# The expert phase rewritten as a three-stage software pipeline over one shared tile table and one output scratch

A Trainium2 kernel in raw Bass, reviewed for correctness before it was run.

## The reference

~~~python
import numpy as np
import jax
import jax.numpy as jnp
def _softmax(x, axis=-1):
    return jax.nn.softmax(x, axis=axis)
def _gelu(x):
    return jax.nn.gelu(x, approximate=True)
def _silu(x):
    return jax.nn.silu(x)
def _sigmoid(x):
    return jax.nn.sigmoid(x)
def _layernorm(x, axis=-1, eps=1e-05):
    m = jnp.mean(x, axis=axis, keepdims=True)
    v = jnp.var(x, axis=axis, keepdims=True)
    return (x - m) / jnp.sqrt(v + eps)
def _scatter_add(tgt, idx, src, axis=0):
    return tgt.at[idx].add(src)
def _segment_sum(src, seg, n):
    return jax.ops.segment_sum(src, seg, n)
kernel_name = 'mk_sandwich_d1_jaxref_r4_3f0395'
def setup_inputs(seed: int=0):
    np.random.seed(seed)
    _w = jnp.asarray
    def _L0_attn_setup():
        import jax, jax.numpy as jnp
        import numpy as np
        D_MODEL = 256
        N_HEADS = 16
        D_HEAD = D_MODEL // N_HEADS
        SCALE = 1.0 / np.sqrt(D_HEAD).astype(np.float32)
        def _feature_map(x):
            return jax.nn.elu(x) + 1.0
        key = jax.random.key(seed)
        ks = jax.random.split(key, 7)
        b, s = (4, 512)
        w = 1.0 / np.sqrt(D_MODEL).astype(np.float32)
        return {'x': jax.random.normal(ks[0], (b, s, D_MODEL), dtype=jnp.float32), 'Wq': jax.random.normal(ks[1], (D_MODEL, D_MODEL), dtype=jnp.float32) * w, 'Wk': jax.random.normal(ks[2], (D_MODEL, D_MODEL), dtype=jnp.float32) * w, 'Wv': jax.random.normal(ks[3], (D_MODEL, D_MODEL), dtype=jnp.float32) * w, 'Wo': jax.random.normal(ks[4], (D_MODEL, D_MODEL), dtype=jnp.float32) * w, 'Wg': jax.random.normal(ks[5], (N_HEADS, D_MODEL), dtype=jnp.float32) * w, 'bg': jax.random.normal(ks[6], (N_HEADS,), dtype=jnp.float32) * 0.02}
    _L0_attn_in = _L0_attn_setup()
    def _L0_ffn_setup():
        import jax, jax.numpy as jnp
        import numpy as np
        EXPERTS = 8
        TOP_K = 2
        def swiglu(x, w1, w2, w3):
            h = x @ w1
            return h * jax.nn.sigmoid(h) * (x @ w2) @ w3
        key = jax.random.key(seed)
        ks = jax.random.split(key, 9)
        B, S, D = (4, 512, 256)
        H = 2 * D
        s = 0.02
        x = jax.random.normal(ks[0], (B, S, D), dtype=jnp.float32)
        gate_w = jax.random.normal(ks[1], (D, EXPERTS), dtype=jnp.float32) * s
        ew1 = jax.random.normal(ks[2], (EXPERTS, D, H), dtype=jnp.float32) * s
        ew2 = jax.random.normal(ks[3], (EXPERTS, D, H), dtype=jnp.float32) * s
        ew3 = jax.random.normal(ks[4], (EXPERTS, H, D), dtype=jnp.float32) * s
        sw1 = jax.random.normal(ks[5], (D, H), dtype=jnp.float32) * s
        sw2 = jax.random.normal(ks[6], (D, H), dtype=jnp.float32) * s
        sw3 = jax.random.normal(ks[7], (H, D), dtype=jnp.float32) * s
        return {'x': x, 'gate_w': gate_w, 'ew1': ew1, 'ew2': ew2, 'ew3': ew3, 'sw1': sw1, 'sw2': sw2, 'sw3': sw3}
    _L0_ffn_in = _L0_ffn_setup()
    _d = {'L0_attn_x': _L0_attn_in['x'], 'L0_attn_Wq': _L0_attn_in['Wq'], 'L0_attn_Wk': _L0_attn_in['Wk'], 'L0_attn_Wv': _L0_attn_in['Wv'], 'L0_attn_Wo': _L0_attn_in['Wo'], 'L0_attn_Wg': _L0_attn_in['Wg'], 'L0_attn_bg': _L0_attn_in['bg'], 'L0_ffn_gate_w': _L0_ffn_in['gate_w'], 'L0_ffn_ew1': _L0_ffn_in['ew1'], 'L0_ffn_ew2': _L0_ffn_in['ew2'], 'L0_ffn_ew3': _L0_ffn_in['ew3'], 'L0_ffn_sw1': _L0_ffn_in['sw1'], 'L0_ffn_sw2': _L0_ffn_in['sw2'], 'L0_ffn_sw3': _L0_ffn_in['sw3']}
    _x0 = _d['L0_attn_x']
    _d['L0_attn_x'] = jax.random.normal(jax.random.fold_in(jax.random.key(seed), 1), (2, 2048, 256), dtype=_x0.dtype)
    del _x0
    return _d
def reference(L0_attn_x, L0_attn_Wq, L0_attn_Wk, L0_attn_Wv, L0_attn_Wo, L0_attn_Wg, L0_attn_bg, L0_ffn_gate_w, L0_ffn_ew1, L0_ffn_ew2, L0_ffn_ew3, L0_ffn_sw1, L0_ffn_sw2, L0_ffn_sw3):
    def _L0_attn_ref(x, Wq, Wk, Wv, Wo, Wg, bg):
        import jax, jax.numpy as jnp
        import numpy as np
        D_MODEL = 256
        N_HEADS = 16
        D_HEAD = D_MODEL // N_HEADS
        SCALE = 1.0 / np.sqrt(D_HEAD).astype(np.float32)
        def _feature_map(x):
            return jax.nn.elu(x) + 1.0
        b, s, _ = x.shape
        q = (x @ Wq.T).reshape(b, s, N_HEADS, D_HEAD)
        k = (x @ Wk.T).reshape(b, s, N_HEADS, D_HEAD)
        v = (x @ Wv.T).reshape(b, s, N_HEADS, D_HEAD)
        q = _feature_map(q * SCALE)
        k = _feature_map(k)
        gate = jax.nn.sigmoid(x @ Wg.T + bg)
        qt = jnp.moveaxis(q, 1, 0)
        kt = jnp.moveaxis(k, 1, 0)
        vt = jnp.moveaxis(v, 1, 0)
        gt = jnp.moveaxis(gate, 1, 0)
        S0 = jnp.zeros((b, N_HEADS, D_HEAD, D_HEAD), dtype=x.dtype)
        def step(S, inp):
            q_t, k_t, v_t, g_t = inp
            S = g_t[:, :, None, None] * S + k_t[..., :, None] * v_t[..., None, :]
            y_t = jnp.einsum('bhi,bhij->bhj', q_t, S)
            return (S, y_t)
        _, ys = jax.lax.scan(step, S0, (qt, kt, vt, gt))
        y = jnp.moveaxis(ys, 0, 1).reshape(b, s, D_MODEL)
        return y @ Wo.T
    def _L0_ffn_ref(x, gate_w, ew1, ew2, ew3, sw1, sw2, sw3):
        import jax, jax.numpy as jnp
        import numpy as np
        EXPERTS = 8
        TOP_K = 2
        def swiglu(x, w1, w2, w3):
            h = x @ w1
            return h * jax.nn.sigmoid(h) * (x @ w2) @ w3
        B, S, D = x.shape
        gate_out = x @ gate_w
        top_v, top_i = jax.lax.top_k(gate_out, TOP_K)
        masked = jnp.full_like(gate_out, -1e+20)
        bi = jnp.arange(B)[:, None, None]
        si = jnp.arange(S)[None, :, None]
        masked = masked.at[bi, si, top_i].set(top_v)
        probs = jax.nn.softmax(masked, axis=-1)
        chosen = jnp.zeros_like(gate_out, dtype=bool).at[bi, si, top_i].set(True)
        w = jnp.where(chosen, probs, 0.0)
        def one_expert(w1, w2, w3, we):
            return swiglu(x, w1, w2, w3) * we[..., None]
        out = jax.vmap(one_expert, in_axes=(0, 0, 0, 2))(ew1, ew2, ew3, w).sum(0)
        out = out + swiglu(x, sw1, sw2, sw3)
        return out
    x = L0_attn_x
    x = x + _layernorm(_L0_attn_ref(_layernorm(x, axis=-1), L0_attn_Wq, L0_attn_Wk, L0_attn_Wv, L0_attn_Wo, L0_attn_Wg, L0_attn_bg), axis=-1)
    x = x + _layernorm(_L0_ffn_ref(_layernorm(x, axis=-1), L0_ffn_gate_w, L0_ffn_ew1, L0_ffn_ew2, L0_ffn_ew3, L0_ffn_sw1, L0_ffn_sw2, L0_ffn_sw3), axis=-1)
    return x
_drawn_inputs = setup_inputs
def setup_inputs(seed=0):
    import zlib
    import numpy as np
    out = dict(_drawn_inputs(seed))
    spreads = {}
    factors = {'L0_attn_bg': 2.829}
    for name, (base, spread) in spreads.items():
        noise = np.random.default_rng([zlib.crc32(name.encode()), seed]).standard_normal(out[name].shape)
        drawn = base * np.exp(spread * noise) if base else spread * noise
        out[name] = jnp.asarray(drawn.astype(out[name].dtype))
    for name, factor in factors.items():
        out[name] = (out[name] * factor).astype(out[name].dtype)
    return out
~~~

## The kernel before

This version passed the check below.

Parts that the change does not touch are left out, as marked.

~~~python
from contextlib import ExitStack
import concourse.bass as bass
from concourse import mybir
ALU = mybir.AluOpType
ACT = mybir.ActivationFunctionType
F32 = mybir.dt.float32
F16 = mybir.dt.float16
BF16 = mybir.dt.bfloat16
U32 = mybir.dt.uint32
I32 = mybir.dt.int32
AX_X = mybir.AxisListType.X
RMAX = bass.bass_isa.ReduceOp.max
EPS = 1e-5
class Step:
    def __init__(self, half, side):
        self.half, self.side = half, side
    @staticmethod
    def of(i):
        return Step(i // 2, i % 2)
    def __add__(self, d):
        q = self.side + d
        return Step(self.half + q // 2, q % 2)
    @property
    def index(self):
        return self.half * 2 + self.side
    @property
    def fixed(self):
        return isinstance(self.half, int)
def due(eng, sem, per, step, k):
    n = step.index * per + k
    if step.fixed and n <= 0:
        return
    eng.wait_ge(sem, n)
def due_dma(eng, sems, step, n=1):
    if step.fixed and step.half < 0:
        return
    eng.wait_ge(sems[step.side], (step.half + 1) * (16 * n))
def sandwich_kernel(nc, x, Wq, Wk, Wv, Wo, Wg, bg, gate_w, ew1, ew2, ew3, sw1, sw2, sw3, out):
    P = 128
    B, SEQ, D = x.shape
    HEADS = Wg.shape[0]
    DH = D // HEADS
    SCALE = float(DH) ** -0.5
    KC = D // P
    GH = P // DH
    GR = HEADS // GH
    SETH = 4
    NS = B * HEADS // SETH
    C = SEQ // P
    TOK = B * SEQ
    E = gate_w.shape[1]
    TOPK = 2
    H = ew1.shape[2]
    HC = H // P
    NE = E + 1
    HEAD = 6
    MW = KC * H
    CAP = TOK + P
    SHARED = E * CAP
    ROWS = SHARED + TOK
    ST = TOK // P
    RT = TOPK * TOK // P + E
    VW = 3 * DH
    assert (B, GR, KC, TOPK) == (2, 2, 2, 2) and C % 2 == 0 and HC * D == MW and RT % 2 == 0
    ctx = ExitStack()
    with ctx:
        def sem(name):
            return ctx.enter_context(nc.semaphore(name))
        def sb(name, shape, dt=F32):
            return ctx.enter_context(nc.sbuf_tensor(name, shape, dt))
        xs_d = nc.dram_tensor("xs_scratch", [ROWS, D], F32).ap()
        ysh_d = nc.dram_tensor("ysh_scratch", [TOK, D], F32).ap()
        yr_d = nc.dram_tensor("yr_scratch", [RT * P, D], F32).ap()
        x1_d = nc.dram_tensor("x1_scratch", [TOK, D], F32).ap()
        bank = [ctx.enter_context(nc.psum_tensor(f"bank{n}", [P, 512], F32)) for n in range(8)]
        W = sb("W", [P, NE, 3, MW])
        W16 = W[:].rearrange("p e m n -> p (e m n)").bitcast(F16).rearrange(
            "p (e m s n) -> p e m s n", e=NE, m=3, s=2)
        ident = sb("ident", [P, P])
        half_neg = sb("half_neg", [P, 2])
        wts_all = sb("wts_all", [P, C, B, TOPK])
        pos_all = sb("pos_all", [P, C, B * TOPK], U32)
        wmax = sb("wmax", [P, 2, NE])
        w_scale = sb("w_scale", [P, 3, NE])
        tab = sb("tab", [1, 2, RT], I32)
        choice_all = sb("choice_all", [P, C, B * TOPK])
        place_all = sb("place_all", [P, C, B * TOPK])
        iota8 = sb("iota8", [P, E])
        capoff = sb("capoff", [P, E])
        rowid = sb("rowid", [P, 1])
        total = sb("total", [P, E])
        pad_row = sb("pad_row", [P, E], U32)
        zrow = sb("zrow", [P, D])
        tile_f = sb("tile_f", [1, RT])
        te = sb("te", [P, 5, E])
        te_i = sb("te_i", [P, E], I32)
        s_w = [sem(f"s_w_loaded{n}") for n in range(2)]
        s_init = sem("s_init")
# ... lines 99 to 101 left out
        def sa(name, shape, dt=F32):
            return phase_a.enter_context(nc.sbuf_tensor(name, shape, dt))
# ... lines 104 to 181 left out
        posi = [sa(f"posi{n}", [P, B * TOPK], U32) for n in range(2)]
        pA, pG, pY, pU, X0, X1 = bank[0:2], bank[2:4], bank[4], bank[5], bank[6], bank[7]
        names = ("wraw_loaded wT_done wT_ready xn_stats rstd1_ready xn_ready xT_done xnT_ready q_done rq_ready"
                 " eq_ready qT_ready k_done rk_ready ek_ready kT_ready g_done eg_ready g1_ready gT_ready ghi_ready"
                 " gpool gparts_ready gam_ready qg_ready qbd_ready v_done v_ready ktok_done gbc_done decay_ready"
                 " A_done probs_ready kd_ready PV_done U_done um_ready state_ready yT_ready o_done o_stats"
                 " rstdo_ready ln_ready x1_ready x1_stats rstd2_ready xn2_ready xn2T_done xn2T_ready gate_done"
                 " top_ready ew_ready chosen_ready prefix_done pos_ready wts_ready csum_ready pool_chain").split()
        S = {n: sem(n) for n in names}
        CONSTANTS = 24
        x_loaded = [sem(f"x_loaded{n}") for n in range(2)]
        xr_loaded = [sem(f"xr_loaded{n}") for n in range(2)]
        x1_stored = [sem(f"x1_stored{n}") for n in range(2)]
        xs_stored = [sem(f"xs_stored{n}") for n in range(2)]
        scattered = [sem(f"scattered{n}") for n in range(2)]
        s_total = sem("s_total")
        s_totals = sem("s_totals")
        s_pad = sem("s_pad_rows")
        s_padded = sem("s_padded")
        s_wmax = sem("s_wmax")
        s_wall = sem("s_wmax_all")
        s_scale = sem("s_scale")
        s_tab = sem("s_table")
        x_by_step = x.rearrange("b (c p) d -> c p b d", p=P)
        x1_by_step = x1_d.rearrange("(b c p) d -> c p b d", b=B, p=P)
        xs_by_step = xs_d[SHARED:SHARED + TOK, :].rearrange("(b c p) d -> c p b d", b=B, p=P)
        def settle(eng):
            eng.nop(nofuse=True)
        def free2(ap):
            return ap.rearrange("p a b -> p (a b)")
        def free3(ap):
            return ap.rearrange("p a b c -> p (a b c)")
        FIRST, LAST = -1, C
        LOOP = (3, C - 1)
        def run_bodies(eng, body):
            for i in range(FIRST, LOOP[0]):
                body(Step.of(i))
# ... lines 219 to 225 left out
        def sync_a(sp):
# ... lines 227 to 236 left out
            def body(i):
                a1, a3 = i + 1, i + -1
                if has(a1):
                    due(sp, S["xn_ready"], B, a1 + -2, B)
                    sp.dma_start(x_in[a1.side][:, :, :], x_by_step[a1.index]).then_inc(x_loaded[a1.side], 16)
                if has(a3):
                    due(sp, S["x1_ready"], 1, a3 + -2, 1)
                    sp.dma_start(x_res[a3.side][:, :, :], x_by_step[a3.index]).then_inc(xr_loaded[a3.side], 16)
                    due(sp, S["x1_ready"], 1, a3, 1)
                    sp.dma_start(x1_by_step[a3.index], x1[a3.side][:, :, :]).then_inc(x1_stored[a3.side], 16)
                    due(sp, S["xn2_ready"], B, a3, B)
                    sp.dma_start(xs_by_step[a3.index], xn2[a3.side][:, :, :]).then_inc(xs_stored[a3.side], 16)
            run_bodies(sp, body)
        def load_experts(act, first, end):
# ... lines 251 to 255 left out
        def scalar_a(act):
# ... lines 257 to 261 left out
            def feature(i, src, done, r_ready, e_ready, used, dst):
                due(act, S[done], 1, i, 1)
                due(act, S["ek_ready" if done == "q_done" else "eq_ready"], 1,
                    i + -1 if done == "q_done" else i, 1)
                act.activation(rneg[:, :], src[:, :], ACT.Relu, scale=-1.0).then_inc(S[r_ready], 1)
                due(act, S[r_ready], 1, i, 1)
                due(act, S[used], 1, i + -1, 1)
                act.activation(dst[:, :], rneg[:, :], ACT.Exp, scale=-1.0).then_inc(S[e_ready], 1)
            def body(i):
                a1, a2, a3 = i + 1, i, i + -1
                if has(a1):
                    due(act, S["xT_done"], 1, a1, 1)
                    due(act, S["v_done"], 1, a1 + -2, 1)
                    act.activation(free2(xnT[a1.side][:, :, :]), X1[:, :], ACT.Copy).then_inc(S["xnT_ready"], 1)
                    feature(a1, X0, "q_done", "rq_ready", "eq_ready", "qT_ready", ef[0])
                    feature(a1, X1, "k_done", "rk_ready", "ek_ready", "kT_ready", ef[1])
                    due(act, S["g_done"], 1, a1, 1)
                    due(act, S["gT_ready"], 1, a1 + -1, 1)
                    for g in range(GR):
                        act.activation(eg[:, g].rearrange("p b t -> p (b t)"), X0[:, g * B * P:(g + 1) * B * P],
                                       ACT.Exp, bias=nbg[:, g:g + 1], scale=-1.0).then_inc(S["eg_ready"], 1)
                if has(a3):
                    due(act, S["xn2T_done"], 1, a3, 1)
                    due(act, S["gate_done"], 1, a3 + -1, 1)
                    act.activation(free2(xn2T[:, :, :]), X1[:, :], ACT.Copy).then_inc(S["xn2T_ready"], 1)
                if has(a1):
                    due(act, S["v_done"], 1, a1, 1)
# ... lines 289 to 301 left out
                if has(a2):
                    due(act, S["PV_done"], NS, a2, NS)
                    due(act, S["o_done"], 1, a2 + -2, 1)
                    act.activation(free3(yT[a2.side][:, :, :, :]), pY[:, :], ACT.Copy).then_inc(S["yT_ready"], 1)
            run_bodies(act, body)
            act.wait_ge(S["U_done"], C)
            act.wait_ge(S["state_ready"], C * GR * B)
            load_experts(act, HEAD, NE)
        def pool_a(pool):
# ... lines 311 to 326 left out
            link(pool.affine_select(out=sel[:, :, :], in_=sel[:, :, :], compare_op=ALU.is_ge, fill=0.0,
                                    base=0, pattern=[[-DH, GH], [0, P]], channel_multiplier=1))
            link(pool.affine_select(out=sel[:, :, :], in_=sel[:, :, :], compare_op=ALU.is_ge, fill=0.0,
                                    base=2, pattern=[[DH, GH], [0, P]], channel_multiplier=-1))
            for dst, low in ((hmask[:, :], 0), (tmp8[:, 0], 1), (tmp8[:, 1], 2)):
                link(pool.memset(dst, 1.0))
                link(pool.affine_select(out=dst, in_=dst, compare_op=ALU.is_ge, fill=0.0,
                                        base=-low, pattern=[[-DH, GH]], channel_multiplier=1))
                link(pool.affine_select(out=dst, in_=dst, compare_op=ALU.is_ge, fill=0.0,
                                        base=DH - 1, pattern=[[DH, GH]], channel_multiplier=-1))
            link(pool.iota(iota8[:, :], pattern=[[1, E]], base=0, channel_multiplier=0,
                           allow_small_or_imprecise_dtypes=True))
            link(pool.iota(capoff[:, :], pattern=[[CAP, E]], base=0, channel_multiplier=0,
                           allow_small_or_imprecise_dtypes=True))
            link(pool.iota(rowid[:, :], pattern=[[0, 1]], base=0, channel_multiplier=1,
                           allow_small_or_imprecise_dtypes=True))
            link(pool.iota(tile_f[:, :], pattern=[[1, RT]], base=0, channel_multiplier=0,
                           allow_small_or_imprecise_dtypes=True))
            link(pool.memset(zrow[:, :], 0.0))
            assert made[0] == CONSTANTS
            def rstd(dst, mv, col, per, i, stats, ready, used):
                due(pool, S[stats], B, i, B)
                settle(pool)
                pool.tensor_scalar(ve[:, col, :], mv[:, :, 1], EPS, None, ALU.add).then_inc(S["pool_chain"], 1)
                due(pool, S["pool_chain"], 3, i, per)
                due(pool, S[used], B, i + -1, B)
                pool.tensor_tensor(dst[:, :], ve[:, col, :], half_neg[:, 0:B], ALU.pow).then_inc(S[ready], 1)
            def block_diagonal(i, b):
                due(pool, S["qT_ready"], 1, i, 1)
# ... lines 356 to 361 left out
            def body(i):
# ... lines 363 to 393 left out
                if has(a1):
# ... lines 395 to 400 left out
                    pool.tensor_tensor(free3(gr1[:, :, :, :]), free3(gT[:, :, :, :]), free3(gt1[:, :, :, :]),
                                       ALU.subtract).then_inc(S["gpool"], 1)
                    due(pool, S["gpool"], 4, a1, 2)
                    due(pool, S["gbc_done"], NS, a1 + -2, NS)
# ... lines 405 to 442 left out
        def tensor_a(pe):
            mm = nc.tensor.matmul
            pe.wait_ge(s_init, CONSTANTS)
            pe.wait_ge(S["wraw_loaded"], 16 * (5 + 2 * HEADS))
            for n in range(5):
# ... lines 448 to 453 left out
            pe.wait_ge(s_vinit, 5)
            def project(i, n, dst, done):
                for g in range(GR):
                    for k in range(KC):
# ... lines 458 to 610 left out
        def scales(link, dve, first, end):
            V = nc.vector
# ... lines 613 to 619 left out
            link(V.tensor_tensor(w_scale[:, 2, at], w_scale[:, 0, at], w_scale[:, 0, at], ALU.mult))
            V.tensor_tensor(w_scale[:, 2, at], w_scale[:, 2, at], w_scale[:, 0, at], ALU.mult).then_inc(s_scale, 1)
        def vector_a(dve):
            V = nc.vector
# ... lines 624 to 626 left out
            for n in range(2):
                V.memset(vp[n][:, :, :, :], 0.0)
                V.memset(gparts[n][:, :, :, :], 0.0)
            dve.wait_ge(s_init, CONSTANTS)
            V.tensor_reduce(part_mask[:, :], tmp8[:, :, :], AX_X, ALU.add).then_inc(s_vinit, 1)
            dve.wait_ge(S["wraw_loaded"], 16 * (5 + 2 * HEADS))
# ... lines 633 to 672 left out
            def body(i):
# ... lines 674 to 750 left out
                if A3:
# ... lines 752 to 762 left out
                    due(dve, S["ew_ready"], 1, a3 + -1, 1)
                    V.tensor_tensor(dv[:, :], mx[:, :, 1], mx[:, :, 0], ALU.subtract).then_inc(S["top_ready"], 1)
                    due(dve, t, 4 + 3 * B, a3, 1 + 2 * B)
                    V.tensor_copy(mif[:, :, :], mi[:, :, :]).then_inc(t, 1)
# ... lines 767 to 781 left out
                if A3:
# ... lines 783 to 787 left out
                    due(dve, c, 3, a3, 2)
                    V.tensor_copy(wts_all[:, bass.ds(a3.index, 1), :, 0], wtmp[:, 1, :].unsqueeze(1)).then_inc(c, 1)
                    V.tensor_tensor(wts_all[:, bass.ds(a3.index, 1), :, 1], wtmp[:, 1, :].unsqueeze(1),
                                    ew[:, :].unsqueeze(1), ALU.mult).then_inc(S["wts_ready"], 1)
                if A2:
                    weigh(a2, 7)
                if A3:
# ... lines 795 to 797 left out
                    N = 3 + B * TOPK
# ... lines 799 to 810 left out
                    due_dma(dve, scattered, a3 + -2, B * TOPK)
                    V.tensor_copy(place_all[:, bass.ds(a3.index, 1), :], posf[:, :].unsqueeze(1)).then_inc(c, 1)
                    V.tensor_copy(choice_all[:, bass.ds(a3.index, 1), :].rearrange("p c (b k) -> p (c b) k", b=B),
                                  mif[:, :, 0:TOPK]).then_inc(c, 1)
# ... lines 815 to 840 left out
            link(V.tensor_tensor(slot[:, 0, :], total[:, :], capoff[:, :], ALU.add))
            link(V.tensor_scalar(slot[:, 1, :], slot[:, 0, :], rowid[:, :], None, ALU.add))
            V.tensor_copy(pad_row[:, :], slot[:, 1, :]).then_inc(s_pad, 1)
            scales(link, dve, 0, HEAD)
            link(V.tensor_scalar(te[:, 0, :], total[:, :], (P - 1) / 2.0, 1.0 / P, ALU.add, ALU.mult))
            link(V.tensor_copy(te_i[:, :], te[:, 0, :]))
            link(V.tensor_copy(te[:, 1, :], te_i[:, :]))
            link(V.memset(te[:, 2, :], 0.0))
            link(V.tensor_tensor_scan(te[:, 3, :], te[:, 1, :], te[:, 2, :], 0.0, ALU.add, ALU.add))
            link(V.tensor_tensor(te[:, 2, :], te[:, 3, :], te[:, 1, :], ALU.subtract))
            link(V.scalar_tensor_tensor(te[:, 4, :], te[:, 2, :], float(P), capoff[:, :], ALU.mult, ALU.subtract))
            n_all = C * B * TOPK
            link(V.tensor_tensor(found[:, :, :], choice_all[:, :, :].rearrange("p c n -> p (c n)").unsqueeze(2)
                                 .broadcast_to([P, n_all, E]),
                                 iota8[:, :].unsqueeze(1).broadcast_to([P, n_all, E]), ALU.is_equal))
            link(V.tensor_tensor(found[:, :, :], found[:, :, :],
                                 te[:, 4, :].unsqueeze(1).broadcast_to([P, n_all, E]), ALU.mult))
            link(V.tensor_reduce(choice_all[:, :, :].rearrange("p c n -> p (c n)"), found[:, :, :], AX_X, ALU.add))
            link(V.tensor_tensor(place_all[:, :, :], place_all[:, :, :], choice_all[:, :, :], ALU.add))
            link(V.tensor_copy(pos_all[:, :, :], place_all[:, :, :]))
            end, tiles = te[0:1, 3, :], te[0:1, 1, :]
            link(V.tensor_tensor(tg[:, 0], tile_f[:, :].unsqueeze(2).broadcast_to([1, RT, E]),
                                 end.unsqueeze(1).broadcast_to([1, RT, E]), ALU.is_ge))
            link(V.tensor_reduce(tb[:, 0, :], tg[:, 0], AX_X, ALU.add))
            link(V.tensor_tensor(tg[:, 1], tg[:, 0], tiles.unsqueeze(1).broadcast_to([1, RT, E]), ALU.mult))
            link(V.tensor_reduce(tb[:, 1, :], tg[:, 1], AX_X, ALU.add))
            link(V.tensor_tensor(tb[:, 2, :], tile_f[:, :], tb[:, 1, :], ALU.subtract))
            link(V.tensor_scalar(tb[:, 3, :], tb[:, 0, :], float(CAP), None, ALU.mult))
            link(V.scalar_tensor_tensor(tb[:, 4, :], tb[:, 2, :], float(P), tb[:, 3, :], ALU.mult, ALU.add))
            link(V.tensor_scalar(tb[:, 5, :], tb[:, 0, :], float(E), None, ALU.is_lt))
            link(V.tensor_tensor(tb[:, 6, :], tb[:, 4, :], tb[:, 5, :], ALU.mult))
            link(V.tensor_scalar(tb[:, 0, :], tb[:, 0, :], 1.0, None, ALU.add))
            link(V.tensor_tensor(tb[:, 0, :], tb[:, 0, :], tb[:, 5, :], ALU.mult))
            link(V.tensor_copy(tab[:, 0, :], tb[:, 0, :]))
            V.tensor_copy(tab[:, 1, :], tb[:, 6, :]).then_inc(s_tab, 1)
        phase_a.close()
        phase_b = ExitStack()
        def sc(name, shape, dt=F32):
            return phase_b.enter_context(nc.sbuf_tensor(name, shape, dt))
        wtmp_b = [sc(f"wtmp_b{n}", [P, MW]) for n in range(2)]
        wtmp_p = sc("wtmp_p", [P, 3, MW])
        xt = [sc(f"xt{n}", [P, D]) for n in range(2)]
        xh = [sc(f"xh{n}", [P, KC, P], F16) for n in range(2)]
        xl = [sc(f"xl{n}", [P, KC, P], F16) for n in range(2)]
        sl = [sc(f"sl{n}", [P, H]) for n in range(2)]
        gg = [sc(f"gg{n}", [P, H]) for n in range(2)]
        gh = [sc(f"gh{n}", [P, HC, P], F16) for n in range(2)]
        gl = [sc(f"gl{n}", [P, HC, P], F16) for n in range(2)]
        yo = [sc(f"yo{n}", [P, D]) for n in range(2)]
        gi = sc("gi", [P, B * TOPK], U32)
        ya = [[sc(f"ya{b}{k}", [P, D]) for k in range(TOPK)] for b in range(B)]
        ysh = [sc(f"ysh{b}", [P, D]) for b in range(B)]
        x1c = [sc(f"x1c{b}", [P, D]) for b in range(B)]
        cmb = [sc(f"cmb{b}", [P, D]) for b in range(B)]
        lnc = [sc(f"lnc{b}", [P, D]) for b in range(B)]
        oc = [sc(f"oc{b}", [P, D]) for b in range(B)]
        stc = sc("stc", [P, B, 6])
        mvc = sc("mvc", [P, B, 2])
        vec = sc("vec", [P, B])
        rsc = sc("rsc", [P, B])
        pT, pH1, pH2, pGT, pYB = bank[0], bank[1:3], bank[3:5], bank[5], bank[6:8]
        NT = ST + RT
        namesB = ("late_chain pool_split experts_split w_scaled w_high w_low xtT_done xh_ready xl_ready h1_done h2_done silu_ready gg_ready ggT_done"
                  " gh_ready gl_ready y_done yo_ready").split()
        T = {n: sem("b_" + n) for n in namesB}
        xt_loaded = [sem(f"xt_loaded{n}") for n in range(2)]
        yo_stored = [sem(f"yo_stored{n}") for n in range(2)]
        HOOK = ST // 4
        def run_tiles(eng, body, midway=None, before_routed=None):
            body(Step.of(0), None)
            body(Step.of(1), None)
            with eng.Fori(1, HOOK) as j:
                body(Step(j, 0), None)
                body(Step(j, 1), None)
            if midway:
                midway()
            with eng.Fori(HOOK, ST // 2) as j:
                body(Step(j, 0), None)
                body(Step(j, 1), None)
            if before_routed:
                before_routed()
            eng.wait_ge(s_tab, 1)
            with eng.Fori(ST // 2, NT // 2) as j:
                body(Step(j, 0), (j - ST // 2) * 2)
                body(Step(j, 1), (j - ST // 2) * 2 + 1)
        def entry(eng, row, col, most):
            return eng.value_load(tab[0:1, row, bass.ds(col, 1)], min_val=0, max_val=most)
        def sync_b(sp):
            for n in range(2):
                sp.wait_ge(xs_stored[n], 16 * C // 2)
                sp.wait_ge(x1_stored[n], 16 * C // 2)
                sp.wait_ge(scattered[n], 16 * B * TOPK * C // 2)
            sp.wait_ge(s_padded, 16 * E)
            def body(t, col):
                row = t.index * P + SHARED if col is None else entry(sp, 1, col, E * CAP - P)
                due(sp, T["xtT_done"], 1, t + -2, 1)
                sp.dma_start(xt[t.side][:, :], xs_d[bass.ds(row, P), :]).then_inc(xt_loaded[t.side], 16)
            run_tiles(sp, body)
        def tensor_b(pe):
            mm = nc.tensor.matmul
            pe.wait_ge(T["w_low"], 3)
            def turn_x(t):
                due_dma(pe, xt_loaded, t)
                due(pe, T["xh_ready"], 1, t + -1, 1)
                due(pe, T["xl_ready"], 1, t + -1, 1)
                for k in range(KC):
                    last = nc.tensor.transpose(pT[:, k * P:(k + 1) * P], xt[t.side][:, k * P:(k + 1) * P], ident[:, :])
                last.then_inc(T["xtT_done"], 1)
            def hidden(t, e, m, dst, done, used):
                due(pe, T["xh_ready"], 1, t, 1)
                due(pe, T["xl_ready"], 1, t, 1)
                due(pe, T[used], 1, t + -2, 1)
                n = 0
# ... lines 954 to 958 left out
                last.then_inc(T[done], 1)
            def turn_g(t):
                due(pe, T["gg_ready"], 1, t, 1)
                due(pe, T["gh_ready"], 1, t + -1, 1)
                due(pe, T["gl_ready"], 1, t + -1, 1)
                for c in range(HC):
                    last = nc.tensor.transpose(pGT[:, c * P:(c + 1) * P], gg[t.side][:, c * P:(c + 1) * P], ident[:, :])
                last.then_inc(T["ggT_done"], 1)
            def project(t, e):
                due(pe, T["gh_ready"], 1, t, 1)
                due(pe, T["gl_ready"], 1, t, 1)
                due(pe, T["yo_ready"], 1, t + -2, 1)
                n = 0
                for c in range(HC):
                    for a, s in ((gh, 0), (gh, 1), (gl, 0)):
                        last = mm(pYB[t.side][:, 0:D], a[t.side][:, c, :],
                                  W16[:, e, 2, s, c * D:(c + 1) * D], start=(n == 0), stop=(n == 3 * HC - 1))
                        n += 1
                last.then_inc(T["y_done"], 1)
            def body(t, col):
                e = 0 if col is None else bass.ds(entry(pe, 0, col, E), 1)
                turn_x(t)
                hidden(t, e, 0, pH1, "h1_done", "silu_ready")
                hidden(t, e, 1, pH2, "h2_done", "gg_ready")
                turn_g(t)
                project(t, e)
            run_tiles(pe, body, before_routed=lambda: pe.wait_ge(T["experts_split"], E))
        def scalar_b(act):
            for m in range(3):
                act.wait_ge(T["w_scaled"], m + 1)
                act.activation(W16[:, 0, m, 0, :], wtmp_b[m % 2][:, :], ACT.Copy).then_inc(T["w_high"], 1)
            def body(t, col):
                e = slice(0, 1) if col is None else bass.ds(entry(act, 0, col, E), 1)
                due(act, T["xtT_done"], 1, t, 1)
                due(act, T["h2_done"], 1, t + -2, 1)
                act.activation(xh[t.side][:, :, :].rearrange("p k t -> p (k t)"), pT[:, 0:D], ACT.Copy)\
                   .then_inc(T["xh_ready"], 1)
                due(act, T["h1_done"], 1, t, 1)
                due(act, T["gg_ready"], 1, t + -2, 1)
                act.activation(sl[t.side][:, :], pH1[t.side][:, :], ACT.Silu, scale=w_scale[:, 0, e])\
                   .then_inc(T["silu_ready"], 1)
                due(act, T["ggT_done"], 1, t, 1)
                due(act, T["y_done"], 1, t + -2, 1)
                act.activation(gh[t.side][:, :, :].rearrange("p c t -> p (c t)"), pGT[:, :], ACT.Copy)\
                   .then_inc(T["gh_ready"], 1)
                due(act, T["yo_ready"], 1, t, 1)
                y_rows = ysh_d[bass.ds(t.index * P, P), :] if col is None else yr_d[bass.ds(col * P, P), :]
                act.dma_start(y_rows, yo[t.side][:, :]).then_inc(yo_stored[t.side], 16)
            act.wait_ge(s_scale, 1)
            run_tiles(act, body)
        def vector_b(dve):
            V = nc.vector
            dve.wait_ge(s_scale, 1)
            for m in range(3):
                V.tensor_scalar(wtmp_b[m % 2][:, :], W[:, 0, m, :], w_scale[:, 1, 0:1], None, ALU.mult)\
                 .then_inc(T["w_scaled"], 1)
                dve.wait_ge(T["w_high"], m + 1)
                dve.wait_ge(T["w_scaled"], m + 1)
                V.tensor_tensor(W16[:, 0, m, 1, :], wtmp_b[m % 2][:, :], W16[:, 0, m, 0, :], ALU.subtract)\
                 .then_inc(T["w_low"], 1)
            n = [0]
            def link(ins):
                n[0] += 1
                ins.then_inc(T["late_chain"], 1)
                dve.wait_ge(T["late_chain"], n[0])
            def late_scale():
                largest(HEAD, NE)
                scales(link, dve, HEAD, NE)
            def body(t, col):
                e = slice(0, 1) if col is None else bass.ds(entry(dve, 0, col, E), 1)
                due(dve, T["xh_ready"], 1, t, 1)
                due(dve, T["h2_done"], 1, t + -2, 1)
                V.tensor_tensor(xl[t.side][:, :, :].rearrange("p k t -> p (k t)"), pT[:, 0:D],
                                xh[t.side][:, :, :].rearrange("p k t -> p (k t)"), ALU.subtract)\
                 .then_inc(T["xl_ready"], 1)
                due(dve, T["silu_ready"], 1, t, 1)
                due(dve, T["h2_done"], 1, t, 1)
                due(dve, T["ggT_done"], 1, t + -2, 1)
                V.scalar_tensor_tensor(gg[t.side][:, :], sl[t.side][:, :], w_scale[:, 1, e], pH2[t.side][:, :],
                                       ALU.mult, ALU.mult).then_inc(T["gg_ready"], 1)
                due(dve, T["gh_ready"], 1, t, 1)
                due(dve, T["y_done"], 1, t + -2, 1)
                V.tensor_tensor(gl[t.side][:, :, :].rearrange("p c t -> p (c t)"), pGT[:, :],
                                gh[t.side][:, :, :].rearrange("p c t -> p (c t)"), ALU.subtract)\
                 .then_inc(T["gl_ready"], 1)
                due(dve, T["y_done"], 1, t, 1)
                due_dma(dve, yo_stored, t + -2)
                V.tensor_scalar(yo[t.side][:, :], pYB[t.side][:, 0:D], w_scale[:, 2, e], None, ALU.mult)\
                 .then_inc(T["yo_ready"], 1)
            run_tiles(dve, body, midway=late_scale)
        def pool_b(pool):
            def split(e):
                whole = W[:, e].rearrange("p m n -> p (m n)")
                if e > 1:
                    pool.wait_ge(T["experts_split"], e - 1)
                pool.tensor_tensor(wtmp_p[:, :, :].rearrange("p m n -> p (m n)"), whole,
                                   w_scale[:, 1, e:e + 1].broadcast_to([P, 3 * MW]), ALU.mult).then_inc(T["pool_split"], 1)
                pool.wait_ge(T["pool_split"], 2 * e - 1)
                settle(pool)
                pool.tensor_copy(W16[:, e, :, 0, :], wtmp_p[:, :, :]).then_inc(T["pool_split"], 1)
                pool.wait_ge(T["pool_split"], 2 * e)
                pool.tensor_tensor(W16[:, e, :, 1, :], wtmp_p[:, :, :], W16[:, e, :, 0, :], ALU.subtract)\
                    .then_inc(T["experts_split"], 1)
            pool.wait_ge(s_scale, 1)
# ... lines 1063 to 1070 left out
        U = {n: sem("c_" + n) for n in namesC}
# ... lines 1072 to 1075 left out
        out_rows = out.rearrange("b s d -> (b s) d")
        def turns(eng, body):
            body(0)
            with eng.Fori(1, C) as c:
                body(c)
        def due_c(eng, sem_, per, c, k):
            if isinstance(c, int) and c * per + k <= 0:
                return
            eng.wait_ge(sem_, c * per + k)
        def sync_c(sp):
            for n in range(2):
                sp.wait_ge(yo_stored[n], 16 * NT // 2)
            def body(c):
                for b in range(B):
                    due_c(sp, U["mix1"], B, c - 1, b + 1)
                    sp.dma_start(ysh[b][:, :], ysh_d[bass.ds(c * P + b * SEQ, P), :]).then_inc(ysh_loaded[b], 16)
                    due_c(sp, U["oc_ready"], B, c - 1, b + 1)
                    sp.dma_start(x1c[b][:, :], x1_d[bass.ds(c * P + b * SEQ, P), :]).then_inc(x1_loaded[b], 16)
                for b in range(B):
                    due_c(sp, U["oc_ready"], B, c, b + 1)
                    sp.dma_start(out_rows[bass.ds(c * P + b * SEQ, P), :], oc[b][:, :]).then_inc(out_stored[b], 16)
            turns(sp, body)
            for b in range(B):
                sp.wait_ge(out_stored[b], 16 * C)
        def pool_c(pool):
            for n in range(2):
                pool.wait_ge(yo_stored[n], 16 * NT // 2)
            def body(c):
                due_c(pool, U["gi_ready"], 1, c, 1)
                for b in range(B):
                    due_c(pool, U["mix2"], B, c - 1, b + 1)
                    for k in range(TOPK):
                        settle(pool)
                        pool.indirect_dma_start(ya[b][k][:, :], None, yr_d[:, :], bass.IndirectOffsetOnAxis(
                            ap=gi[:, b * TOPK + k:b * TOPK + k + 1], axis=0)).then_inc(ya_loaded[b], 16)
                due_c(pool, U["stats_ready"], B, c, B)
                settle(pool)
                pool.tensor_scalar(vec[:, :], mvc[:, :, 1], EPS, None, ALU.add).then_inc(U["vare"], 1)
                due_c(pool, U["vare"], 1, c, 1)
                due_c(pool, U["lnc_ready"], B, c - 1, B)
                pool.tensor_tensor(rsc[:, :], vec[:, :], half_neg[:, 0:B], ALU.pow).then_inc(U["rstd_ready"], 1)
                for b in range(B):
                    due_c(pool, U["lnc_ready"], B, c, b + 1)
# ... lines 1119 to 1122 left out
        def vector_c(dve):
            V = nc.vector
            def body(c):
                for b in range(B):
                    due_c(dve, ya_loaded[b], 16 * TOPK, c - 1, 16 * TOPK)
                V.tensor_copy(gi[:, :].unsqueeze(1), pos_all[:, bass.ds(c, 1), :]).then_inc(U["gi_ready"], 1)
                for b in range(B):
                    due_c(dve, ya_loaded[b], 16 * TOPK, c, 16 * TOPK)
                    due_c(dve, ysh_loaded[b], 16, c, 16)
                    due_c(dve, U["lnc_ready"], B, c - 1, b + 1)
                    V.scalar_tensor_tensor(cmb[b][:, :], ya[b][0][:, :], wts_all[:, bass.ds(c, 1), b, 0],
                                           ysh[b][:, :], ALU.mult, ALU.add).then_inc(U["mix1"], 1)
                    due_c(dve, U["mix1"], B, c, b + 1)
                    V.scalar_tensor_tensor(cmb[b][:, :], ya[b][1][:, :], wts_all[:, bass.ds(c, 1), b, 1],
# ... lines 1137 to 1144 left out
                for b in range(B):
                    due_c(dve, U["stats_ready"], B, c, b + 1)
                    due_c(dve, U["oc_ready"], B, c - 1, b + 1)
                    V.tensor_scalar(lnc[b][:, :], cmb[b][:, :], mvc[:, b, 0:1], rsc[:, b:b + 1],
                                    ALU.subtract, ALU.mult).then_inc(U["lnc_ready"], 1)
            turns(dve, body)
        phase_b.close()
# ... lines 1152 to 1175 left out
_INS = ['L0_attn_x', 'L0_attn_Wq', 'L0_attn_Wk', 'L0_attn_Wv', 'L0_attn_Wo', 'L0_attn_Wg', 'L0_attn_bg',
        'L0_ffn_gate_w', 'L0_ffn_ew1', 'L0_ffn_ew2', 'L0_ffn_ew3', 'L0_ffn_sw1', 'L0_ffn_sw2', 'L0_ffn_sw3']
_OUTS = [((2, 2048, 256), 'float32')]
def kernel(**inputs):
# ... lines 1180 to 1185 left out
    for name in _INS:
        a = _np.ascontiguousarray(inputs[name])
        arrays[f"in_{name}_dram"] = a
        args.append(nc.dram_tensor(f"in_{name}_dram", a.shape, _mybir.dt.from_np(a.dtype), kind="ExternalInput").ap())
    for i, (shape, dtype) in enumerate(_OUTS):
        dt = _mybir.dt.from_np(_np.dtype(dtype))
        args.append(nc.dram_tensor(f"out_{i}_dram", shape, dt, kind="ExternalOutput").ap())
# ... lines 1193 to 1196 left out
~~~

## The change

The feed-forward phase treats shared and routed tiles uniformly. A 104-entry table gives each tile its expert and source row, and one DRAM scratch `ys_d` holds every tile's output. Each engine's body is skewed so that the transpose of tile t+1, the hidden matmuls of tile t and the output projection of tile t-1 overlap. The sync engine prefetches two tiles ahead and also takes over the output stores from the scalar engine. Routed positions move up by `ST` tiles so the gather indexes the merged scratch.

~~~diff
--- before.py
+++ after.py
@@ -60,18 +60,18 @@
     ROWS = SHARED + TOK
     ST = TOK // P
     RT = TOPK * TOK // P + E
     VW = 3 * DH
+    NT = ST + RT
     assert (B, GR, KC, TOPK) == (2, 2, 2, 2) and C % 2 == 0 and HC * D == MW and RT % 2 == 0
     ctx = ExitStack()
     with ctx:
         def sem(name):
             return ctx.enter_context(nc.semaphore(name))
         def sb(name, shape, dt=F32):
             return ctx.enter_context(nc.sbuf_tensor(name, shape, dt))
         xs_d = nc.dram_tensor("xs_scratch", [ROWS, D], F32).ap()
-        ysh_d = nc.dram_tensor("ysh_scratch", [TOK, D], F32).ap()
-        yr_d = nc.dram_tensor("yr_scratch", [RT * P, D], F32).ap()
+        ys_d = nc.dram_tensor("ys_scratch", [NT * P, D], F32).ap()
         x1_d = nc.dram_tensor("x1_scratch", [TOK, D], F32).ap()
         bank = [ctx.enter_context(nc.psum_tensor(f"bank{n}", [P, 512], F32)) for n in range(8)]
         W = sb("W", [P, NE, 3, MW])
         W16 = W[:].rearrange("p e m n -> p (e m n)").bitcast(F16).rearrange(
@@ -81,9 +81,9 @@
         wts_all = sb("wts_all", [P, C, B, TOPK])
         pos_all = sb("pos_all", [P, C, B * TOPK], U32)
         wmax = sb("wmax", [P, 2, NE])
         w_scale = sb("w_scale", [P, 3, NE])
-        tab = sb("tab", [1, 2, RT], I32)
+        tab = sb("tab", [1, 2, NT], I32)
         choice_all = sb("choice_all", [P, C, B * TOPK])
         place_all = sb("place_all", [P, C, B * TOPK])
         iota8 = sb("iota8", [P, E])
         capoff = sb("capoff", [P, E])
@@ -187,9 +187,9 @@
                  " A_done probs_ready kd_ready PV_done U_done um_ready state_ready yT_ready o_done o_stats"
                  " rstdo_ready ln_ready x1_ready x1_stats rstd2_ready xn2_ready xn2T_done xn2T_ready gate_done"
                  " top_ready ew_ready chosen_ready prefix_done pos_ready wts_ready csum_ready pool_chain").split()
         S = {n: sem(n) for n in names}
-        CONSTANTS = 24
+        CONSTANTS = 26
         x_loaded = [sem(f"x_loaded{n}") for n in range(2)]
         xr_loaded = [sem(f"xr_loaded{n}") for n in range(2)]
         x1_stored = [sem(f"x1_stored{n}") for n in range(2)]
         xs_stored = [sem(f"xs_stored{n}") for n in range(2)]
@@ -342,8 +342,10 @@
                            allow_small_or_imprecise_dtypes=True))
             link(pool.iota(tile_f[:, :], pattern=[[1, RT]], base=0, channel_multiplier=0,
                            allow_small_or_imprecise_dtypes=True))
             link(pool.memset(zrow[:, :], 0.0))
+            link(pool.memset(tab[:, 0, 0:ST], 0))
+            link(pool.iota(tab[:, 1, 0:ST], pattern=[[P, ST]], base=SHARED, channel_multiplier=0))
             assert made[0] == CONSTANTS
             def rstd(dst, mv, col, per, i, stats, ready, used):
                 due(pool, S[stats], B, i, B)
                 settle(pool)
@@ -846,9 +848,10 @@
             link(V.tensor_copy(te_i[:, :], te[:, 0, :]))
             link(V.tensor_copy(te[:, 1, :], te_i[:, :]))
             link(V.memset(te[:, 2, :], 0.0))
             link(V.tensor_tensor_scan(te[:, 3, :], te[:, 1, :], te[:, 2, :], 0.0, ALU.add, ALU.add))
-            link(V.tensor_tensor(te[:, 2, :], te[:, 3, :], te[:, 1, :], ALU.subtract))
+            link(V.tensor_tensor(te[:, 0, :], te[:, 3, :], te[:, 1, :], ALU.subtract))
+            link(V.tensor_scalar(te[:, 2, :], te[:, 0, :], float(ST), None, ALU.add))
             link(V.scalar_tensor_tensor(te[:, 4, :], te[:, 2, :], float(P), capoff[:, :], ALU.mult, ALU.subtract))
             n_all = C * B * TOPK
             link(V.tensor_tensor(found[:, :, :], choice_all[:, :, :].rearrange("p c n -> p (c n)").unsqueeze(2)
                                  .broadcast_to([P, n_all, E]),
@@ -870,10 +873,10 @@
             link(V.tensor_scalar(tb[:, 5, :], tb[:, 0, :], float(E), None, ALU.is_lt))
             link(V.tensor_tensor(tb[:, 6, :], tb[:, 4, :], tb[:, 5, :], ALU.mult))
             link(V.tensor_scalar(tb[:, 0, :], tb[:, 0, :], 1.0, None, ALU.add))
             link(V.tensor_tensor(tb[:, 0, :], tb[:, 0, :], tb[:, 5, :], ALU.mult))
-            link(V.tensor_copy(tab[:, 0, :], tb[:, 0, :]))
-            V.tensor_copy(tab[:, 1, :], tb[:, 6, :]).then_inc(s_tab, 1)
+            link(V.tensor_copy(tab[:, 0, ST:NT], tb[:, 0, :]))
+            V.tensor_copy(tab[:, 1, ST:NT], tb[:, 6, :]).then_inc(s_tab, 1)
         phase_a.close()
         phase_b = ExitStack()
         def sc(name, shape, dt=F32):
             return phase_b.enter_context(nc.sbuf_tensor(name, shape, dt))
@@ -898,44 +901,56 @@
         mvc = sc("mvc", [P, B, 2])
         vec = sc("vec", [P, B])
         rsc = sc("rsc", [P, B])
         pT, pH1, pH2, pGT, pYB = bank[0], bank[1:3], bank[3:5], bank[5], bank[6:8]
-        NT = ST + RT
         namesB = ("late_chain pool_split experts_split w_scaled w_high w_low xtT_done xh_ready xl_ready h1_done h2_done silu_ready gg_ready ggT_done"
                   " gh_ready gl_ready y_done yo_ready").split()
         T = {n: sem("b_" + n) for n in namesB}
         xt_loaded = [sem(f"xt_loaded{n}") for n in range(2)]
         yo_stored = [sem(f"yo_stored{n}") for n in range(2)]
         HOOK = ST // 4
         def run_tiles(eng, body, midway=None, before_routed=None):
-            body(Step.of(0), None)
-            body(Step.of(1), None)
+            for t in range(-2, 2):
+                body(Step.of(t))
             with eng.Fori(1, HOOK) as j:
-                body(Step(j, 0), None)
-                body(Step(j, 1), None)
+                body(Step(j, 0))
+                body(Step(j, 1))
             if midway:
                 midway()
-            with eng.Fori(HOOK, ST // 2) as j:
-                body(Step(j, 0), None)
-                body(Step(j, 1), None)
+            with eng.Fori(HOOK, ST // 2 - 1) as j:
+                body(Step(j, 0))
+                body(Step(j, 1))
             if before_routed:
                 before_routed()
             eng.wait_ge(s_tab, 1)
-            with eng.Fori(ST // 2, NT // 2) as j:
-                body(Step(j, 0), (j - ST // 2) * 2)
-                body(Step(j, 1), (j - ST // 2) * 2 + 1)
-        def entry(eng, row, col, most):
-            return eng.value_load(tab[0:1, row, bass.ds(col, 1)], min_val=0, max_val=most)
+            with eng.Fori(ST // 2 - 1, NT // 2 - 1) as j:
+                body(Step(j, 0))
+                body(Step(j, 1))
+            for t in range(NT - 2, NT + 1):
+                body(Step.of(t))
+        def is_tile(t):
+            return not t.fixed or 0 <= t.index < NT
+        def entry(eng, row, t, most):
+            return eng.value_load(tab[0:1, row, bass.ds(t.index, 1)], min_val=0, max_val=most)
+        def expert_of(eng, t):
+            if t.fixed and t.index < ST:
+                return bass.ds(0, 1)
+            return bass.ds(entry(eng, 0, t, E), 1)
         def sync_b(sp):
             for n in range(2):
                 sp.wait_ge(xs_stored[n], 16 * C // 2)
                 sp.wait_ge(x1_stored[n], 16 * C // 2)
                 sp.wait_ge(scattered[n], 16 * B * TOPK * C // 2)
             sp.wait_ge(s_padded, 16 * E)
-            def body(t, col):
-                row = t.index * P + SHARED if col is None else entry(sp, 1, col, E * CAP - P)
-                due(sp, T["xtT_done"], 1, t + -2, 1)
-                sp.dma_start(xt[t.side][:, :], xs_d[bass.ds(row, P), :]).then_inc(xt_loaded[t.side], 16)
+            def body(t):
+                if is_tile(t + 2):
+                    due(sp, T["xtT_done"], 1, t, 1)
+                    row = entry(sp, 1, t + 2, SHARED + TOK - P)
+                    sp.dma_start(xt[t.side][:, :], xs_d[bass.ds(row, P), :]).then_inc(xt_loaded[t.side], 16)
+                if is_tile(t + -1):
+                    due(sp, T["yo_ready"], 1, t + -1, 1)
+                    sp.dma_start(ys_d[bass.ds((t + -1).index * P, P), :], yo[1 - t.side][:, :])\
+                      .then_inc(yo_stored[1 - t.side], 16)
             run_tiles(sp, body)
         def tensor_b(pe):
             mm = nc.tensor.matmul
             pe.wait_ge(T["w_low"], 3)
@@ -974,37 +989,44 @@
                         last = mm(pYB[t.side][:, 0:D], a[t.side][:, c, :],
                                   W16[:, e, 2, s, c * D:(c + 1) * D], start=(n == 0), stop=(n == 3 * HC - 1))
                         n += 1
                 last.then_inc(T["y_done"], 1)
-            def body(t, col):
-                e = 0 if col is None else bass.ds(entry(pe, 0, col, E), 1)
-                turn_x(t)
-                hidden(t, e, 0, pH1, "h1_done", "silu_ready")
-                hidden(t, e, 1, pH2, "h2_done", "gg_ready")
-                turn_g(t)
-                project(t, e)
+            def body(t):
+                if is_tile(t + 1):
+                    turn_x(t + 1)
+                if is_tile(t):
+                    e = expert_of(pe, t)
+                    hidden(t, e, 0, pH1, "h1_done", "silu_ready")
+                if is_tile(t + -1):
+                    turn_g(t + -1)
+                if is_tile(t):
+                    hidden(t, e, 1, pH2, "h2_done", "gg_ready")
+                if is_tile(t + -1):
+                    project(t + -1, expert_of(pe, t + -1))
             run_tiles(pe, body, before_routed=lambda: pe.wait_ge(T["experts_split"], E))
         def scalar_b(act):
             for m in range(3):
                 act.wait_ge(T["w_scaled"], m + 1)
                 act.activation(W16[:, 0, m, 0, :], wtmp_b[m % 2][:, :], ACT.Copy).then_inc(T["w_high"], 1)
-            def body(t, col):
-                e = slice(0, 1) if col is None else bass.ds(entry(act, 0, col, E), 1)
-                due(act, T["xtT_done"], 1, t, 1)
-                due(act, T["h2_done"], 1, t + -2, 1)
-                act.activation(xh[t.side][:, :, :].rearrange("p k t -> p (k t)"), pT[:, 0:D], ACT.Copy)\
-                   .then_inc(T["xh_ready"], 1)
-                due(act, T["h1_done"], 1, t, 1)
-                due(act, T["gg_ready"], 1, t + -2, 1)
-                act.activation(sl[t.side][:, :], pH1[t.side][:, :], ACT.Silu, scale=w_scale[:, 0, e])\
-                   .then_inc(T["silu_ready"], 1)
-                due(act, T["ggT_done"], 1, t, 1)
-                due(act, T["y_done"], 1, t + -2, 1)
-                act.activation(gh[t.side][:, :, :].rearrange("p c t -> p (c t)"), pGT[:, :], ACT.Copy)\
-                   .then_inc(T["gh_ready"], 1)
-                due(act, T["yo_ready"], 1, t, 1)
-                y_rows = ysh_d[bass.ds(t.index * P, P), :] if col is None else yr_d[bass.ds(col * P, P), :]
-                act.dma_start(y_rows, yo[t.side][:, :]).then_inc(yo_stored[t.side], 16)
+            def body(t):
+                if is_tile(t + 1):
+                    u = t + 1
+                    due(act, T["xtT_done"], 1, u, 1)
+                    due(act, T["h2_done"], 1, u + -2, 1)
+                    act.activation(xh[u.side][:, :, :].rearrange("p k t -> p (k t)"), pT[:, 0:D], ACT.Copy)\
+                       .then_inc(T["xh_ready"], 1)
+                if is_tile(t + -1):
+                    u = t + -1
+                    due(act, T["ggT_done"], 1, u, 1)
+                    due(act, T["y_done"], 1, u + -2, 1)
+                    act.activation(gh[u.side][:, :, :].rearrange("p c t -> p (c t)"), pGT[:, :], ACT.Copy)\
+                       .then_inc(T["gh_ready"], 1)
+                if is_tile(t):
+                    e = expert_of(act, t)
+                    due(act, T["h1_done"], 1, t, 1)
+                    due(act, T["gg_ready"], 1, t + -2, 1)
+                    act.activation(sl[t.side][:, :], pH1[t.side][:, :], ACT.Silu, scale=w_scale[:, 0, e])\
+                       .then_inc(T["silu_ready"], 1)
             act.wait_ge(s_scale, 1)
             run_tiles(act, body)
         def vector_b(dve):
             V = nc.vector
@@ -1023,29 +1045,37 @@
                 dve.wait_ge(T["late_chain"], n[0])
             def late_scale():
                 largest(HEAD, NE)
                 scales(link, dve, HEAD, NE)
-            def body(t, col):
-                e = slice(0, 1) if col is None else bass.ds(entry(dve, 0, col, E), 1)
-                due(dve, T["xh_ready"], 1, t, 1)
-                due(dve, T["h2_done"], 1, t + -2, 1)
-                V.tensor_tensor(xl[t.side][:, :, :].rearrange("p k t -> p (k t)"), pT[:, 0:D],
-                                xh[t.side][:, :, :].rearrange("p k t -> p (k t)"), ALU.subtract)\
-                 .then_inc(T["xl_ready"], 1)
-                due(dve, T["silu_ready"], 1, t, 1)
-                due(dve, T["h2_done"], 1, t, 1)
-                due(dve, T["ggT_done"], 1, t + -2, 1)
-                V.scalar_tensor_tensor(gg[t.side][:, :], sl[t.side][:, :], w_scale[:, 1, e], pH2[t.side][:, :],
-                                       ALU.mult, ALU.mult).then_inc(T["gg_ready"], 1)
-                due(dve, T["gh_ready"], 1, t, 1)
-                due(dve, T["y_done"], 1, t + -2, 1)
-                V.tensor_tensor(gl[t.side][:, :, :].rearrange("p c t -> p (c t)"), pGT[:, :],
-                                gh[t.side][:, :, :].rearrange("p c t -> p (c t)"), ALU.subtract)\
-                 .then_inc(T["gl_ready"], 1)
-                due(dve, T["y_done"], 1, t, 1)
-                due_dma(dve, yo_stored, t + -2)
-                V.tensor_scalar(yo[t.side][:, :], pYB[t.side][:, 0:D], w_scale[:, 2, e], None, ALU.mult)\
-                 .then_inc(T["yo_ready"], 1)
+            def body(t):
+                if is_tile(t + 1):
+                    u = t + 1
+                    due(dve, T["xh_ready"], 1, u, 1)
+                    due(dve, T["h2_done"], 1, u + -2, 1)
+                    V.tensor_tensor(xl[u.side][:, :, :].rearrange("p k t -> p (k t)"), pT[:, 0:D],
+                                    xh[u.side][:, :, :].rearrange("p k t -> p (k t)"), ALU.subtract)\
+                     .then_inc(T["xl_ready"], 1)
+                if is_tile(t + -1):
+                    u = t + -1
+                    due(dve, T["gh_ready"], 1, u, 1)
+                    due(dve, T["y_done"], 1, u + -2, 1)
+                    V.tensor_tensor(gl[u.side][:, :, :].rearrange("p c t -> p (c t)"), pGT[:, :],
+                                    gh[u.side][:, :, :].rearrange("p c t -> p (c t)"), ALU.subtract)\
+                     .then_inc(T["gl_ready"], 1)
+                if is_tile(t):
+                    e = expert_of(dve, t)
+                    due(dve, T["silu_ready"], 1, t, 1)
+                    due(dve, T["h2_done"], 1, t, 1)
+                    due(dve, T["ggT_done"], 1, t + -2, 1)
+                    V.scalar_tensor_tensor(gg[t.side][:, :], sl[t.side][:, :], w_scale[:, 1, e], pH2[t.side][:, :],
+                                           ALU.mult, ALU.mult).then_inc(T["gg_ready"], 1)
+                if is_tile(t + -1):
+                    u = t + -1
+                    e = expert_of(dve, u)
+                    due(dve, T["y_done"], 1, u, 1)
+                    due_dma(dve, yo_stored, u + -2)
+                    V.tensor_scalar(yo[u.side][:, :], pYB[u.side][:, 0:D], w_scale[:, 2, e], None, ALU.mult)\
+                     .then_inc(T["yo_ready"], 1)
             run_tiles(dve, body, midway=late_scale)
         def pool_b(pool):
             def split(e):
                 whole = W[:, e].rearrange("p m n -> p (m n)")
@@ -1087,9 +1117,9 @@
                 sp.wait_ge(yo_stored[n], 16 * NT // 2)
             def body(c):
                 for b in range(B):
                     due_c(sp, U["mix1"], B, c - 1, b + 1)
-                    sp.dma_start(ysh[b][:, :], ysh_d[bass.ds(c * P + b * SEQ, P), :]).then_inc(ysh_loaded[b], 16)
+                    sp.dma_start(ysh[b][:, :], ys_d[bass.ds(c * P + b * SEQ, P), :]).then_inc(ysh_loaded[b], 16)
                     due_c(sp, U["oc_ready"], B, c - 1, b + 1)
                     sp.dma_start(x1c[b][:, :], x1_d[bass.ds(c * P + b * SEQ, P), :]).then_inc(x1_loaded[b], 16)
                 for b in range(B):
                     due_c(sp, U["oc_ready"], B, c, b + 1)
@@ -1105,9 +1135,9 @@
                 for b in range(B):
                     due_c(pool, U["mix2"], B, c - 1, b + 1)
                     for k in range(TOPK):
                         settle(pool)
-                        pool.indirect_dma_start(ya[b][k][:, :], None, yr_d[:, :], bass.IndirectOffsetOnAxis(
+                        pool.indirect_dma_start(ya[b][k][:, :], None, ys_d[:, :], bass.IndirectOffsetOnAxis(
                             ap=gi[:, b * TOPK + k:b * TOPK + k + 1], axis=0)).then_inc(ya_loaded[b], 16)
                 due_c(pool, U["stats_ready"], B, c, B)
                 settle(pool)
                 pool.tensor_scalar(vec[:, :], mvc[:, :, 1], EPS, None, ALU.add).then_inc(U["vare"], 1)
~~~

## The check

The check is the build for the chip, then a run in the instruction-level simulator with its race detector on. The run must end, and the outputs must be finite and agree with the reference within bounds. The ways it can end:

A. it passes
B. a data race: two accesses to the same memory (SBUF, PSUM or DRAM) that nothing orders, a PSUM bank conflict among them
C. a semaphore race: a wait that different increments can meet, or an increment or clear that is not ordered with a wait and can change what the wait sees
D. deadlock or hang: instructions wait on each other for ever, whether the build finds the cycle, the simulator stops, or the run times out
E. NaN or inf turns up in an output or on the way
F. wrong values: finite, but they differ from the reference by more than the check allows
G. a read of memory that was never written or still holds another tile's data, or an access out of bounds
H. the build refuses the kernel: no space, an operand or instruction that the hardware rules do not allow, or a check of the builder such as low-precision accumulation
I. the chip stops the program with an error

## The review, before the run

Sizes: ST = 32, RT = 72, NT = 104, SHARED = 33792, HOOK = 8.

**Trips.** `run_tiles` visits t = -2..1, 2..15, 16..29, 30..101 and 102..104, each once.
- Sync loads tile t+2, so tiles 0..103, and stores tile t-1, also 0..103.
- PE, ACT and DVE cover t+1, t and t-1 over 0..103 under `is_tile`.
- Each `yo_stored` side gets 52 stores, which is 832 and matches `16 * NT // 2`.

**Table.** Pool writes columns 0..31 and DVE writes `ST:NT`.
- Before `s_tab`, the largest column read is 31 (sync, t = 29). Column 32 is first read at t = 30, after the wait.
- Sync may read columns 0 and 1 while DVE still writes columns 32 and up; the bytes are disjoint.
- The pool writes are counted: 24 + 2 = 26, with the assert. PE and DVE wait for `CONSTANTS`, ACT follows through `s_scale`, and sync through the phase-A stores.
- The last iota value is 33792 + 31·128 = 37760, equal to the `value_load` limit. Row + 128 = ROWS.

**Deadlock.** The PE order at t is turn_x(t+1), hidden0(t), turn_g(t-1), hidden1(t), project(t-1).
- turn_g(t-1) needs gg(t-1) from DVE body t-1.
- project(t-1) needs gh and gl of t-1. ACT and DVE issue these before silu(t) and gg(t), and they wait only on ggT_done(t-1), which PE has already signalled.
- gg(t) needs h2_done(t), which precedes project(t-1). yo(t-1) comes last.
- Sync's load of t+2 precedes its store of t-1, and that load needs only turn_x(t) from PE body t-1. No cycle.
- `late_scale` keeps its place after tile 15. PE now waits for `experts_split` two tiles earlier, at t = 30; the pool needs no PE work from t = 30 on to finish, so this is safe.

**Buffers.**
- `xt`: the reload of t+2 waits for xtT_done ≥ t+1.
- `xh` and `xl` wait for h2_done(u-2). `gh` and `gl` wait for y_done(u-2).
- `sl` waits for gg_ready(t-2), and `gg` waits for ggT_done(t-2).
- `yo` waits for its store two tiles back, so each DMA semaphore has one transfer in flight.

**PSUM.** `pT` is rewritten only after xh and xl of the previous tile, and `pGT` only after gh and gl. `pH1`, `pH2` and `pYB` alternate sides and wait on silu_ready, gg_ready and yo_ready two tiles back. Matmul groups stay whole and do not interleave within a bank.

**Experts.** project(t-1) and yo(t-1) use the entry for t-1, while silu and gg use t. At t = 32 the projection still reads entry 31, which is expert 0. In the shared loops the dynamic expert resolves to 0, disjoint from the experts that the pool is splitting. Earlier code already kept dynamic-row DMAs in flight together, so the detector must use resolved addresses.

**Positions.** `te[:, 4]` = (start + 32)·128 − e·CAP, added to e·CAP + rank, gives the row in `ys_d`. The maximum is 13311, exact in fp32. `end` and `tiles` stay unshifted. Reuse of `te[:, 0]` follows its last read and is linked.

**Least trusted: the first dynamic trip.** At j = 1, t = 2, the stages for tile 1 wait on tile -1.
- `y_done` and `yo_ready` give (j-2)·2+1+1 = 0.
- `due_dma(dve, yo_stored, u + -2)` gives (j-2+1)·16 = 0.
- The `fixed` guards do not skip these, so a register-valued wait for 0 is issued with an intermediate of -1. A wait for ≥ 0 passes at once, and nothing goes below 0. The earlier code visible here kept such dynamic values at 1 or above.

**Smaller doubts.**
- PE and DVE issue many more `value_load`s, 17 sites each, which presses on registers.
- `tab` grows by 256 bytes per partition, while part of the phase-A allocation is not shown.
- The iota base exceeds 16 bits.

Chances: A 79%, B 4%, C 3%, D 3%, E 1%, F 3%, G 1%, H 5%, I 1%.

Forecast: A

## The result

The version passed the check.

## Which parts matter

Each of these was run through the same check:

- the change without its part at lines 850 to 902 (from `link(V.tensor_tensor(te[:, 2, :], te[:, 3, :], te[:, 1, :], ALU.subtra`) of the kernel before: was refused by the build ("AssertionError: tensor_copy free size mismatch: AP[0] has 104 elements per partition, AP[1] has 72 elements per partition /   line 1223, in kernel: sandwich_kernel(nc, *args) /   line 1197, in sandwich_kernel: @block.vector")

## Why

The run passed, so the orders below hold in the simulator. Each slip named is not run.

**Order of stages.** The PE body for t is turn_x(t+1), hidden0(t), turn_g(t-1), hidden1(t), project(t-1).
- project(t-1) waits for `gh_ready` and `gl_ready` of t-1.
- The DVE body issues xl(t+1), gl(t-1), gg(t), yo(t-1), so gl(t-1) comes before the yo that needs `y_done` of t-1.
- A slip: place yo(t-1) ahead of gl(t-1). DVE would stand at `due(dve, T["y_done"], 1, u, 1)`. PE would stand in `project` at `due(pe, T["gl_ready"], 1, t, 1)`, and gl would be behind DVE's own wait. That is a deadlock at tile 0.

**Ends of the pipeline.** `is_tile` returns true for every loop trip, so only the peeled trips are tested for range.
- The fixed trips -2..1, the loops from 2 to 101 and the fixed trips 102..104 keep every stage inside tiles 0..103.
- The last loop trip is t = 101, and its load reads column 103, the last of 104.
- A slip: end the last loop at `NT // 2`. Sync would ask for columns 104 and 105 at t = 102 and 103, out of bounds.

**The table.** Pool writes columns 0..31 and DVE writes `ST:NT`. Sync looks two tiles ahead.
- The loop before `eng.wait_ge(s_tab, 1)` ends at t = 29, which reads column 31. Column 32 is read at t = 30 (j = 15, side 0), after the wait.
- A slip: keep the old boundary `ST // 2`. Sync would read columns 32 and 33 before its wait on `s_tab`. It would then lean on the indirect path through DVE's later instructions, `w_low` and `xtT_done`, with no wait on the copy itself.

**Single PSUM banks.** `pT` and `pGT` have one copy each.
- turn_x waits for xh and xl of the previous tile, and turn_g for gh and gl of the previous one.
- ACT and DVE do not read the same bank at once: xl waits for `xh_ready`, and gl waits for `gh_ready`.

**Reuse and counts.** The skew moves some readers one body later, and the waits still go back two tiles, the depth of each pair of buffers.
- gg(t) waits for `ggT_done` of t-2, and yo(u) waits for the store of u-2.
- Each side of `yo_stored` receives 52 stores, a count of 832, which equals `16 * NT // 2`.

**Row numbers.** Tile t is stored at row t·128 of `ys_d`, so a routed tile lies 32 tiles further on than in the old scratch. `link(V.tensor_scalar(te[:, 2, :], te[:, 0, :], float(ST), None, ALU.add))` moves the gather by the same 32. With 0 in place of `float(ST)` the gather would read rows 4096 too early: finite but wrong values.

**Waits at zero.** At t = 2 the tile-1 stages on PE (`yo_ready` in `project`), ACT and DVE wait on tile -1, with register counts of 0. The pass shows that these are met.

**What the part left out shows.** Without lines 850 to 902 the build stopped at "tensor_copy free size mismatch: AP[0] has 104 elements per partition, AP[1] has 72 elements per partition". This ties the wider `tab` to the `ST:NT` copies. The same part holds the row shift, but the refusal came before any simulation, so nothing run tests the shift alone. No run isolates the stage order, the loop boundaries or the waits at zero. Some phase-A and pool lines are left out, so the split of the experts is judged by the pass only.

## On a chip

Whether the overlap makes the kernel faster, and how the register-valued waits for 0 and the many `value_load` sites behave on silicon, is shown by nothing here. The Trainium skill's page on DMA warns against two in-flight transfers sharing a semaphore; by the code, each `xt_loaded` and `yo_stored` semaphore has one transfer in flight, so that hazard appears closed.

## The review in hindsight

The review forecast A and was right. Two steps decided it: the count of trips against `is_tile`, with column 32 first read after `s_tab`, and the walk through the PE order against the DVE and ACT orders. The place it trusted least, the wait for 0 on the first dynamic trip, was worked out with the right numbers and proved harmless in the simulator.

Two small flaws remain. "they wait only on ggT_done(t-1)" is incomplete: gh and gl also wait for `y_done` of t-3, gl waits for `gh_ready`, and xh and xl of t+1 stand before them in the queues. These waits are met by earlier PE work or by ACT and DVE work that rests on it, so the conclusion stands. "The iota base exceeds 16 bits" is loose, since 33792 is below 65536 and only passes the signed limit.

## What to carry to other kernels

When a loop is skewed into stages, write each engine's body in issue order and check that no stage waits on something queued behind itself through another engine. Check each gate against the lookahead of the engine that waits there, and check that what raises the gate does not wait on work now placed behind it: here a load two tiles ahead moved the table wait two tiles earlier. When two scratch arrays merge, check the writer's row, the gather's row and the width of the table together; the build caught the width, but a missing row offset need not be caught there.
